# A change to a kernel

A Trainium2 kernel in raw Bass. Each change is traced through the code before it is run; then its result is given, and at the end why.

## The inputs

From the reference program:

~~~python
kernel_name = 'mk_rec_standalone_d1_rec_r8_55eb64'
_drawn_inputs = setup_inputs
def setup_inputs(seed: int=0):
    np.random.seed(seed)
    _w = jnp.asarray
    def _rec_inputs():
        import jax
        import jax.numpy as jnp
        _rk = jax.random.key(seed)
        r_x = -0.000849101 + 1.0004 * jax.random.normal(jax.random.fold_in(_rk, 1), (512, 39, 16), jnp.float32)
        return r_x
    r_x = _rec_inputs()
    def _L0_rec_setup():
        import jax, jax.numpy as jnp
        import numpy as np
        LAYER_SIZES = [128, 128, 128]
        F0 = 39
        D = 16
        B = 256
        key = jax.random.key(seed)
        ks = jax.random.split(key, 4)
        field_nums = [F0, LAYER_SIZES[0] // 2, LAYER_SIZES[1] // 2]
        x = jax.random.normal(ks[0], (B, F0, D), dtype=jnp.float32)
        W0 = jax.random.normal(ks[1], (F0 * field_nums[0], LAYER_SIZES[0]), dtype=jnp.float32) * 0.05
        W1 = jax.random.normal(ks[2], (F0 * field_nums[1], LAYER_SIZES[1]), dtype=jnp.float32) * 0.05
        W2 = jax.random.normal(ks[3], (F0 * field_nums[2], LAYER_SIZES[2]), dtype=jnp.float32) * 0.05
        b0 = jnp.zeros((LAYER_SIZES[0],), jnp.float32)
        b1 = jnp.zeros((LAYER_SIZES[1],), jnp.float32)
        b2 = jnp.zeros((LAYER_SIZES[2],), jnp.float32)
        return {'x': x, 'W0': W0, 'W1': W1, 'W2': W2, 'b0': b0, 'b1': b1, 'b2': b2}
    _L0_rec_all = _L0_rec_setup()
    _L0_rec_in = {k: v for k, v in _L0_rec_all.items() if k in ('W0', 'W1', 'W2', 'b0', 'b1', 'b2')}
    del _L0_rec_all
    return {'r_x': r_x, 'L0_rec_W0': _L0_rec_in['W0'], 'L0_rec_W1': _L0_rec_in['W1'], 'L0_rec_W2': _L0_rec_in['W2'], 'L0_rec_b0': _L0_rec_in['b0'], 'L0_rec_b1': _L0_rec_in['b1'], 'L0_rec_b2': _L0_rec_in['b2']}
def setup_inputs(seed=0):
    import zlib
    import numpy as np
    out = dict(_drawn_inputs(seed))
    spreads = {'L0_rec_b0': (0.0, 0.308), 'L0_rec_b1': (0.0, 0.481), 'L0_rec_b2': (0.0, 0.486)}
    factors = {}
    for name, (base, spread) in spreads.items():
        noise = np.random.default_rng([zlib.crc32(name.encode()), seed]).standard_normal(out[name].shape)
        drawn = base * np.exp(spread * noise) if base else spread * noise
        out[name] = jnp.asarray(drawn.astype(out[name].dtype))
    for name, factor in factors.items():
        out[name] = (out[name] * factor).astype(out[name].dtype)
    return out
~~~

## The kernel

This version passes the check below.

~~~python
from contextlib import ExitStack
import concourse.bass as bass
from concourse import mybir
F32 = mybir.dt.float32
F32R = mybir.dt.float32r
ALU = mybir.AluOpType
ACT = mybir.ActivationFunctionType
AX_X = mybir.AxisListType.X
FIELDS = 39
DIM = 16
BATCH = 512
SIZE = 128
HALF = SIZE // 2
COLS = BATCH * DIM
N = 512
BLOCKS = COLS // N
PAIRS = BLOCKS // 2
BB = N // DIM
SHIFTS = FIELDS // 2 + 1
PER = 3
T0 = -(-SHIFTS // PER)
P0 = PER * FIELDS
P0_LAST = (SHIFTS - PER * (T0 - 1)) * FIELDS
T12 = -(-FIELDS // 2)
G = 2
TILES = (T0, T12, T12)
KINDS = ("WPWP", "PWPWPPVPPV", "PPWPVPPWPV")
G12 = len(KINDS[1])
SCHEDULE = "111112100122221001212222"
ORDER_1_0 = ((1, "W"), (3, "W"), (0, "W"), (2, "W"), (6, "W"), (4, "P"), (7, "W"), (5, "P"), (8, "P"), (9, "V"))
SCHEDULE_1 = "000011111211222211212222"
RELU1_AT_1 = 4
SPLIT2_AT_1, LOW2_AT_1 = 6, 7
WHOLE_RING, RAW_RING, HI_RING, LO_RING = 4, 4, 6, 4
V_LAG = 2
WARM = 14
XREP_AT = 5
RELU0_AT = 21
RELU1_AT = 0
RELU2_AT = 3
SUM1_AT = 7
SUM2_AT = 8
assert KINDS[1][-1] == KINDS[2][-1] == "V"
def steps(schedule):
    seen, full = [0, 0, 0], []
    for c in schedule:
        layer = int(c)
        full.append((layer, seen[layer], KINDS[layer][seen[layer]]))
        seen[layer] += 1
    assert seen == [len(k) for k in KINDS]
    return full
STEP = steps(SCHEDULE)
BEGIN = {-1: [(0, g, "W") for g in range(len(KINDS[0]))],
         0: [(0, g, "W") for g in range(len(KINDS[0]))] + [(1, g, k) for g, k in ORDER_1_0],
         1: steps(SCHEDULE_1)}
def order(j):
    if isinstance(j, int):
        return [e for e in BEGIN.get(j, STEP) if 0 <= j + (1, 0, -1)[e[0]] < BLOCKS]
    return STEP
def before(kinds, j, pos):
    here = sum(e[2] in kinds for e in order(j)[:pos])
    if isinstance(j, int):
        return here + sum(e[2] in kinds for i in range(-1, j) for e in order(i))
    return before(kinds, 1, 0) + (j - 1) * sum(e[2] in kinds for e in STEP) + here
def first_of(j, layer):
    return next(g for l, g, _ in order(j) if l == layer)
def tiles_of(layer, g):
    return range(G * g, min(G * g + G, TILES[layer]))
def rows_of(layer, t):
    if layer == 0:
        return P0 if t < T0 - 1 else P0_LAST
    return 128
def weight_places():
    place, n = {}, {"split": 0, "whole": 0}
    for layer, g, kind in sorted(STEP):
        for t in tiles_of(layer, g):
            if kind != "W":
                place[layer, t] = n["split"]
                n["split"] += 1
            elif layer:
                place[layer, t] = n["whole"]
                n["whole"] += 1
            else:
                place[layer, t] = t
    return place, n["split"], n["whole"]
PLACE, N_SPLIT, N_WHOLE = weight_places()
SPLIT_TILES = [[t for l, g, k in sorted(STEP) if l == layer and k != "W" for t in tiles_of(l, g)]
               for layer in range(3)]
SPLIT_FROM = [PLACE[layer, ts[0]] for layer, ts in enumerate(SPLIT_TILES)]
SPLIT_COUNT = [len(ts) for ts in SPLIT_TILES]
SPLIT0 = [(PLACE[0, tiles_of(0, g)[0]], tiles_of(0, g)) for g, k in enumerate(KINDS[0]) if k != "W"]
FOLD = (range(0, G), range(G, T0))
assert sorted(g for g, _ in ORDER_1_0) == list(range(G12))
assert len(SPLIT0) > 0 and SPLIT_COUNT[1] <= 16 and SPLIT_COUNT[2] <= 16
def cin(nc, x, x0, w0a, w0b, w1, w2, w_rest, b, out):
    with ExitStack() as ctx:
        def sb(name, shape, dt=F32):
            return ctx.enter_context(nc.sbuf_tensor(name, shape, dt))
        def psum(name, shape):
            return ctx.enter_context(nc.psum_tensor(name, shape, F32))
        def sem(name):
            return ctx.enter_context(nc.semaphore(name))
        w0 = sb("w0", [128, T0, SIZE])
        w_whole = sb("w_whole", [128, N_WHOLE, SIZE])
        w_hi = sb("w_hi", [128, N_SPLIT, SIZE], F32R)
        w_lo = sb("w_lo", [128, N_SPLIT, SIZE], F32R)
        bias = sb("bias", [128, 3])
        xfirst = sb("xfirst", [128, 1 + T0, N])
        xshift = xfirst[0:P0, 1:1 + T0, :]
        xwide = sb("xwide", [128, 2, T12, N])
        z_whole = sb("z_whole", [128, WHOLE_RING, G, N])
        z_raw = sb("z_raw", [128, RAW_RING, G, N])
        z_hi = sb("z_hi", [128, HI_RING, G, N], F32R)
        z_lo = sb("z_lo", [128, LO_RING, G, N], F32R)
        zeros = sb("zeros", [128, N], F32R)
        direct = sb("direct", [128, 2, N])
        last = sb("last", [128, N])
        sums01 = sb("sums01", [128, BATCH])
        sums2 = sb("sums2", [128, BATCH])
        acc = [psum(f"acc{l}", [128, N]) for l in range(3)]
        h = [psum("h0", [128, N]), psum("h1", [128, N])]
        xrep_psum = psum("xrep_psum", [128, N])
        z_psum = psum("z_psum", [128, G, N])
        stage = [None, xwide[:, 1, T12 - 4:T12, :].rearrange("p a (b s) -> p (a b) s", s=SIZE),
                 xwide[:, 1, T12 - 8:T12 - 4, :].rearrange("p a (b s) -> p (a b) s", s=SIZE)]
        xsecond = xwide[:, 1, 0:1 + T0, :]
        w0_parts = z_raw[:].rearrange("p a g n -> p (a g n)")
        w0_part = [w0_parts[:, 0:2 * G * SIZE].rearrange("p (e t s) -> p e t s", e=2, s=SIZE),
                   w0_parts[:, 2 * G * SIZE:2 * T0 * SIZE].rearrange("p (e t s) -> p e t s", e=2, s=SIZE)]
        w0_in = [sem("w0_in0"), sem("w0_in1")]
        w0_folded = sem("w0_folded")
        w_staged = [None, sem("w1_staged"), sem("w2_staged")]
        w_whole_in = sem("w_whole_in")
        w_hi_made = sem("w_hi_made")
        w_lo_made = sem("w_lo_made")
        w1_lo_made = sem("w1_lo_made")
        w2_lo_made = sem("w2_lo_made")
        bias_in = sem("bias_in")
        xfirst_in = sem("xfirst_in")
        xfirst_head_in = [sem("xfirst_head_in0"), sem("xfirst_head_in1")]
        xsecond_in = [sem("xsecond_in0"), sem("xsecond_in1")]
        xw_in = [[sem(f"xw_in{p}_{g}") for g in range(G12)] for p in range(2)]
        made = {k: sem(f"z_made_{k}") for k in "WPV"}
        hi_made = sem("hi_made")
        lo_made = {"P": sem("lo_made_P"), "V": sem("lo_made_V")}
        whole_used = sem("whole_used")
        split_used = sem("split_used")
        xrep_ready = sem("xrep_ready")
        h_ready = [sem("h0_ready"), sem("h1_ready")]
        acc_read = [sem(f"acc_read{l}") for l in range(3)]
        summed = sem("summed")
        zero_set = sem("zero_set")
        zeros_made = sem("zeros_made")
        out_sent = sem("out_sent")
        def step_of(pair, par):
            return 2 * pair + 1 + par
        def slot(kinds, pair, par, pos, ring):
            j = step_of(pair, par)
            return before(kinds, j if isinstance(j, int) else 3 + par, pos) % ring
        for kinds, ring in (("W", WHOLE_RING), ("P", RAW_RING), ("PV", HI_RING), ("PV", LO_RING)):
            assert 2 * sum(e[2] in kinds for e in STEP) % ring == 0
        def place_of(j, layer):
            return [e[:2] for e in order(j)].index((layer, len(KINDS[layer]) - 1))
        def made_all(j, layer):
            at = place_of(j, layer)
            kind = order(j)[at][2]
            return made[kind], before(kind, j, at) + 1
        def ready(eng, semaphore, value):
            if not isinstance(value, int) or value > 0:
                eng.wait_ge(semaphore, value)
        def take(eng, z, hi, lo, layer, g):
            n = len(tiles_of(layer, g))
            rows = P0 if layer == 0 else 128
            if layer and g == G12 - 1:
                under = slice(HALF, 128)
                eng.tensor_tensor(lo[:, 0:n - 1, :], z[:, 0:n - 1, :], hi[:, 0:n - 1, :].bitcast(F32), ALU.subtract)
                return eng.tensor_tensor(hi[under, n - 1, :], z[under, n - 1, :], hi[under, n - 1, :].bitcast(F32),
                                         ALU.subtract)
            return eng.tensor_tensor(lo[0:rows, 0:n, :], z[0:rows, 0:n, :], hi[0:rows, 0:n, :].bitcast(F32),
                                     ALU.subtract)
        block = ctx.enter_context(nc.Block())
        @block.sync
        def _(sp):
            def load_first(j, landed, slots=range(1 + T0), tile=xfirst):
                src = bass.AP(x0.tensor, x0.offset + 128 * (1 + T0) * N * j + N * slots[0],
                              [[(1 + T0) * N, 128], [1, len(slots) * N]])
                sp.dma_start(tile[:, slots[0]:slots[-1] + 1, :], src).then_inc(landed, 16)
            def load_wide(j, half, g):
                src = bass.AP(x.tensor, x.offset + 128 * T12 * N * j + 128 * G * N * g, [[G * N, 128], [1, G * N]])
                sp.dma_start(xwide[:, half, G * g:G * (g + 1), :], src).then_inc(xw_in[half][g], 16)
            def refill(pair, par):
                j = step_of(pair, par)
                for pos, (layer, g, kind) in enumerate(order(j)):
                    if layer == 0 and g == len(KINDS[0]) - 1 and not (isinstance(j, int) and j + 2 >= BLOCKS):
                        sp.wait_ge(*made_all(j, 0))
                        load_first(j + 2, xfirst_in)
                    if layer == 2 and not (isinstance(j, int) and j + 1 >= BLOCKS):
                        sp.wait_ge(made[kind], before(kind, j, pos) + 1)
                        load_wide(j + 1, par, g)
            load_first(0, xfirst_head_in[0], range(0, 1 + G))
            sp.dma_start(w0_part[0], w0a).then_inc(w0_in[0], 16)
            sp.dma_start(w0_part[1], w0b).then_inc(w0_in[1], 16)
            load_first(0, xfirst_head_in[1], range(1 + G, 1 + 2 * G))
            sp.dma_start(bias[:], b).then_inc(bias_in, 16)
            load_first(0, xfirst_in, range(1 + 2 * G, 1 + T0))
            load_first(1, xsecond_in[0], range(0, 1 + G), xsecond)
            load_first(1, xsecond_in[1], range(1 + G, 1 + T0), xsecond)
            load_wide(0, 0, ORDER_1_0[0][0])
            sp.dma_start(w_whole[:], w_rest).then_inc(w_whole_in, 16)
            load_wide(0, 0, ORDER_1_0[1][0])
            sp.dma_start(stage[1][:, 0:SPLIT_COUNT[1], :], w1).then_inc(w_staged[1], 16)
            for g, _ in ORDER_1_0[2:]:
                load_wide(0, 0, g)
            sp.wait_ge(*made_all(-1, 0))
            load_first(2, xfirst_in)
            sp.wait_ge(*made_all(0, 0))
            for g in range(2):
                load_wide(1, 1, g)
            sp.dma_start(stage[2][:, 0:SPLIT_COUNT[2], :], w2).then_inc(w_staged[2], 16)
            for g in range(2, G12 - 4):
                load_wide(1, 1, g)
            sp.wait_ge(w1_lo_made, 1)
            sp.wait_ge(whole_used, before("W", 1, 0))
            for g in range(G12 - 2, G12):
                load_wide(1, 1, g)
            sp.wait_ge(w2_lo_made, 1)
            for g in range(G12 - 4, G12 - 2):
                load_wide(1, 1, g)
            for par in range(2):
                refill(0, par)
            with sp.Fori(1, PAIRS - 2) as pair:
                for par in range(2):
                    refill(pair, par)
            for par in range(2):
                refill(PAIRS - 2, par)
            done = BATCH - BB
            sp.wait_ge(summed, 2 * BLOCKS - 1)
            sp.dma_start(out[0:HALF, :], sums01[HALF:SIZE, :]).then_inc(out_sent, 16)
            sp.dma_start(out[HALF:SIZE, :], sums01[0:HALF, :]).then_inc(out_sent, 16)
            sp.dma_start(out[SIZE:2 * SIZE, 0:done], sums2[:, 0:done]).then_inc(out_sent, 16)
            sp.wait_ge(summed, 2 * BLOCKS)
            sp.dma_start(out[SIZE:2 * SIZE, done:BATCH], sums2[:, done:BATCH]).then_inc(out_sent, 16)
            sp.wait_ge(out_sent, 64)
        @block.vector
        def _(dve):
            def products(pair, par, pos):
                j = step_of(pair, par)
                layer, g, kind = order(j)[pos]
                n = len(tiles_of(layer, g))
                rows = P0 if layer == 0 else 128
                if layer == 0:
                    if isinstance(j, int) and j == -1:
                        if g < len(xfirst_head_in):
                            dve.wait_ge(xfirst_head_in[g], 16)
                        elif g == len(xfirst_head_in):
                            dve.wait_ge(xfirst_in, 16)
                    elif isinstance(j, int) and j == 0:
                        if g < len(xsecond_in):
                            dve.wait_ge(xsecond_in[g], 16)
                    elif g == 0:
                        dve.wait_ge(xrep_ready, j)
                        dve.wait_ge(xfirst_in, 16 * (j + 1))
                    if isinstance(j, int) and j < 1:
                        tile = xfirst if j < 0 else xsecond
                        in0 = tile[0:P0, 0:1, :].to_broadcast([P0, n, N])
                        in1 = tile[0:P0, 1 + G * g:1 + G * g + n, :]
                    else:
                        in0 = xrep_psum[0:P0, None, :].to_broadcast([P0, n, N])
                        in1 = xshift[:, G * g:G * g + n, :]
                elif layer == 1:
                    if g == first_of(j, 1):
                        dve.wait_ge(h_ready[0], 2 * (j + 1))
                    dve.wait_ge(xw_in[1 - par][g], 16 * (pair + par + 1))
                    in0 = h[0][:, None, :].to_broadcast([128, n, N])
                    in1 = xwide[:, 1 - par, G * g:G * g + n, :]
                else:
                    if g == 0:
                        dve.wait_ge(h_ready[1], 2 * j)
                    in0 = h[1][:, None, :].to_broadcast([128, n, N])
                    in1 = xwide[:, par, G * g:G * g + n, :]
                number = before(kind, j, pos)
                if kind == "W":
                    ready(dve, whole_used, number - WHOLE_RING + 1)
                    dst = z_whole[0:rows, slot("W", pair, par, pos, WHOLE_RING), 0:n, :]
                elif kind == "P":
                    ready(dve, lo_made["P"], number - RAW_RING + 1)
                    dst = z_raw[0:rows, slot("P", pair, par, pos, RAW_RING), 0:n, :]
                else:
                    ready(dve, lo_made["V"], number)
                    dst = z_psum[0:rows, 0:n, :]
                nc.vector.tensor_tensor(dst, in0, in1, ALU.mult).then_inc(made[kind], 1)
            def subtract(pair, par, pos):
                j = step_of(pair, par)
                layer, g, _ = order(j)[pos]
                number = before("PV", j, pos)
                dve.wait_ge(hi_made, number + 1)
                ready(dve, split_used, number - LO_RING + 1)
                take(nc.vector, z_psum,
                     z_hi[:, slot("PV", pair, par, pos, HI_RING)],
                     z_lo[:, slot("PV", pair, par, pos, LO_RING)], layer, g).then_inc(lo_made["V"], 1)
            def sum_direct(j, half):
                dve.wait_ge(acc_read[1], j + 1)
                nc.vector.tensor_reduce(sums01[:, bass.ds(BB * j, BB)],
                                        direct[:, half, :].rearrange("p (b d) -> p b d", d=DIM),
                                        AX_X, ALU.add).then_inc(summed, 1)
            def sum_last(j):
                dve.wait_ge(acc_read[2], j + 1)
                nc.vector.tensor_reduce(sums2[:, bass.ds(BB * j, BB)],
                                        last[:].rearrange("p (b d) -> p b d", d=DIM),
                                        AX_X, ALU.add).then_inc(summed, 1)
            def step(pair, par):
                j = step_of(pair, par)
                late = []
                if (not isinstance(j, int) or j > 1) and order(j - 1)[-1][2] == "V":
                    late.append((V_LAG - 1, pair + par - 1, 1 - par, len(order(j - 1)) - 1))
                for pos, (layer, g, kind) in enumerate(order(j)):
                    while late and (kind == "V" or pos > late[0][0]):
                        subtract(*late.pop(0)[1:])
                    if pos == SUM1_AT and not (isinstance(j, int) and j < 1):
                        sum_direct(j - 1, par)
                    if pos == SUM2_AT and not (isinstance(j, int) and j < 2):
                        sum_last(j - 2)
                    if isinstance(j, int) and j == 1 and pos == LOW2_AT_1:
                        a, n = SPLIT_FROM[2], SPLIT_COUNT[2]
                        dve.wait_ge(w_hi_made, len(SPLIT0) + 2)
                        nc.vector.tensor_tensor(w_lo[:, a:a + n, :], stage[2][:, 0:n, :],
                                                w_hi[:, a:a + n, :].bitcast(F32), ALU.subtract).then_inc(w2_lo_made, 1)
                    products(pair, par, pos)
                    if kind == "V":
                        late.append((pos + V_LAG, pair, par, pos))
                kept = order(j)[-1][2] == "V" and not (isinstance(j, int) and j == 0)
                for p in late[:-1] if kept else late:
                    subtract(*p[1:])
            def fold(k):
                ts = FOLD[k]
                dve.wait_ge(w0_in[k], 16)
                nc.vector.tensor_tensor(w0[:, ts[0]:ts[-1] + 1, :], w0_part[k][:, 0], w0_part[k][:, 1],
                                        ALU.add).then_inc(w0_folded, 1)
            zero = z_whole[:, WHOLE_RING - 1, 0, :]
            nc.vector.memset(zero, 0.0).then_inc(zero_set, 1)
            dve.wait_ge(zero_set, 1)
            nc.vector.tensor_copy(zeros[:], zero).then_inc(zeros_made, 1)
            dve.wait_ge(zeros_made, 1)
            products(-1, 0, 0)
            fold(0)
            fold(1)
            for pos in range(1, len(order(-1))):
                products(-1, 0, pos)
            step(-1, 1)
            for par in range(2):
                step(0, par)
            with dve.Fori(1, PAIRS - 1) as pair:
                for par in range(2):
                    step(pair, par)
            for par in range(2):
                step(PAIRS - 1, par)
            subtract(PAIRS - 1, 1, len(order(BLOCKS)) - 1)
            sum_last(BLOCKS - 1)
        @block.gpsimd
        def _(pool):
            def subtract(pair, par, pos):
                j = step_of(pair, par)
                layer, g, _ = order(j)[pos]
                number = before("PV", j, pos)
                pool.wait_ge(hi_made, number + 1)
                ready(pool, split_used, number - LO_RING + 1)
                take(nc.gpsimd, z_raw[:, slot("P", pair, par, pos, RAW_RING)],
                     z_hi[:, slot("PV", pair, par, pos, HI_RING)],
                     z_lo[:, slot("PV", pair, par, pos, LO_RING)], layer, g).then_inc(lo_made["P"], 1)
            def step(pair, par):
                j = step_of(pair, par)
                for pos, (layer, g, kind) in enumerate(order(j)):
                    if kind == "P":
                        subtract(pair, par, pos)
            def split(raw, a, n, rows, hi_count):
                pool.wait_ge(w_hi_made, hi_count)
                return nc.gpsimd.tensor_tensor(w_lo[0:rows, a:a + n, :], raw, w_hi[0:rows, a:a + n, :].bitcast(F32),
                                               ALU.subtract)
            for i, (a, ts) in enumerate(SPLIT0):
                split(w0[0:P0, ts[0]:ts[-1] + 1, :], a, len(ts), P0, i + 1).then_inc(w_lo_made, 1)
            split(stage[1][:, 0:SPLIT_COUNT[1], :], SPLIT_FROM[1], SPLIT_COUNT[1], 128,
                  len(SPLIT0) + 1).then_inc(w1_lo_made, 1)
            step(-1, 1)
            for par in range(2):
                step(0, par)
            with pool.Fori(1, PAIRS - 1) as pair:
                for par in range(2):
                    step(pair, par)
            for par in range(2):
                step(PAIRS - 1, par)
        @block.tensor
        def _(pe):
            def contract(pair, par, pos):
                j = step_of(pair, par)
                layer, g, kind = order(j)[pos]
                ts = tiles_of(layer, g)
                last_g = g == len(KINDS[layer]) - 1
                first_g = g == first_of(j, layer)
                dst = acc[layer][:, :]
                number = before(kind, j, pos)
                def matmul(w, z, t, first, final):
                    rows = rows_of(layer, t)
                    place = t if w is w0 else PLACE[layer, t] - (SPLIT_FROM[1] if w is stage[1] else 0)
                    return nc.tensor.matmul(dst, w[0:rows, place, :], z[0:rows, t - G * g, :],
                                            start=first and first_g and t == G * g,
                                            stop=final and t == TILES[layer] - 1)
                if first_g:
                    if layer == 2 and isinstance(j, int) and j == 1:
                        pe.wait_ge(w2_lo_made, 1)
                    ready(pe, acc_read[layer], j + (1, 0, -1)[layer])
                if kind == "W":
                    pe.wait_ge(made["W"], number + 1)
                    z = z_whole[:, slot("W", pair, par, pos, WHOLE_RING)]
                    w = w0 if layer == 0 else w_whole
                    if layer == 1 and isinstance(j, int) and j == 0 and g == first_of(j, 1):
                        pe.wait_ge(w_whole_in, 16)
                    if layer and KINDS[layer][g] != "W":
                        pe.wait_ge(w_staged[1], 16)
                        w = stage[1]
                    for t in ts:
                        mm = matmul(w, z, t, True, True)
                    mm.then_inc(whole_used, 1)
                    return
                if isinstance(j, int) and (layer, j) == (0, 1):
                    pe.wait_ge(w_lo_made, len(SPLIT0))
                if isinstance(j, int) and (layer, j) == (1, 0):
                    pe.wait_ge(w1_lo_made, 1)
                pe.wait_ge(hi_made, before("PV", j, pos) + 1)
                hi = z_hi[:, slot("PV", pair, par, pos, HI_RING)]
                stacked = ts[-1] if layer and last_g else None
                ts = [t for t in ts if t != stacked]
                for t in ts:
                    matmul(w_hi, hi, t, True, False)
                for t in ts:
                    matmul(w_lo, hi, t, False, False)
                pe.wait_ge(lo_made[kind], number + 1)
                lo = z_lo[:, slot("PV", pair, par, pos, LO_RING)]
                for t in ts:
                    mm = matmul(w_hi, lo, t, False, stacked is None)
                if stacked is not None:
                    matmul(w_hi, hi, stacked, False, False)
                    mm = matmul(w_lo, hi, stacked, False, True)
                mm.then_inc(split_used, 1)
            def step(pair, par):
                for pos in range(len(order(step_of(pair, par)))):
                    contract(pair, par, pos)
            pe.wait_ge(zeros_made, 1)
            for _ in range(WARM):
                nc.tensor.matmul(acc[2][:, :], zeros[:, 0:SIZE], zeros[:], start=True, stop=True)
            pe.wait_ge(w0_folded, 1)
            contract(-1, 0, 0)
            pe.wait_ge(w0_folded, 2)
            for pos in range(1, len(order(-1))):
                contract(-1, 0, pos)
            step(-1, 1)
            for par in range(2):
                step(0, par)
            with pe.Fori(1, PAIRS - 1) as pair:
                for par in range(2):
                    step(pair, par)
            for par in range(2):
                step(PAIRS - 1, par)
        @block.scalar
        def _(act):
            def high_part(pair, par, pos):
                j = step_of(pair, par)
                layer, g, kind = order(j)[pos]
                n = len(tiles_of(layer, g))
                rows = P0 if layer == 0 else 128
                act.wait_ge(made[kind], before(kind, j, pos) + 1)
                ready(act, split_used, before("PV", j, pos) - HI_RING + 1)
                if kind == "P":
                    src = z_raw[0:rows, slot("P", pair, par, pos, RAW_RING), 0:n, :]
                else:
                    src = z_psum[0:rows, 0:n, :]
                nc.scalar.copy(z_hi[0:rows, slot("PV", pair, par, pos, HI_RING), 0:n, :], src).then_inc(hi_made, 1)
            def relu(dst, src, layer, rows):
                return nc.scalar.activation(dst, src, ACT.Relu, bias=bias[rows, layer:layer + 1])
            def wait_acc(layer, j):
                at = place_of(j, layer)
                if order(j)[at][2] == "W":
                    act.wait_ge(whole_used, before("W", j, at) + 1)
                else:
                    act.wait_ge(split_used, before("PV", j, at) + 1)
            def copy_xrep(j):
                act.wait_ge(xfirst_in, 16 * (j + 1))
                if not isinstance(j, int) or j > 1:
                    act.wait_ge(*made_all(j - 1, 0))
                nc.scalar.copy(xrep_psum[0:P0, :], xfirst[0:P0, 0, :]).then_inc(xrep_ready, 1)
            def relu0(j, half):
                wait_acc(0, j)
                if not isinstance(j, int) or j >= 0:
                    act.wait_ge(*made_all(j, 1))
                a = acc[0]
                relu(h[0][0:HALF, :], a[0:HALF, :], 0, slice(0, HALF)).then_inc(h_ready[0], 1)
                relu(h[0][HALF:, :], a[0:HALF, :], 0, slice(0, HALF)).then_inc(h_ready[0], 1)
                relu(direct[HALF:, half, :], a[HALF:, :], 0, slice(HALF, SIZE)).then_inc(acc_read[0], 1)
            def relu1(j, half):
                wait_acc(1, j - 1)
                if not isinstance(j, int) or j > 1:
                    act.wait_ge(*made_all(j - 1, 2))
                a = acc[1]
                relu(h[1][0:HALF, :], a[HALF:, :], 1, slice(HALF, SIZE)).then_inc(h_ready[1], 1)
                relu(h[1][HALF:, :], a[HALF:, :], 1, slice(HALF, SIZE)).then_inc(h_ready[1], 1)
                relu(direct[0:HALF, half, :], a[0:HALF, :], 1, slice(0, HALF)).then_inc(acc_read[1], 1)
            def relu2(j):
                wait_acc(2, j - 1)
                relu(last[:], acc[2][:, :], 2, slice(0, SIZE)).then_inc(acc_read[2], 1)
            def step(pair, par):
                j = step_of(pair, par)
                def has(low, high):
                    return not isinstance(j, int) or low <= j <= high
                for pos, (layer, g, kind) in enumerate(order(j)):
                    if pos == XREP_AT and has(2, BLOCKS - 2):
                        copy_xrep(j)
                    if pos == RELU0_AT and has(1, BLOCKS - 2):
                        relu0(j, par)
                    if pos == (RELU1_AT_1 if isinstance(j, int) and j == 1 else RELU1_AT) and has(1, BLOCKS):
                        relu1(j, par)
                    if pos == RELU2_AT and has(2, BLOCKS):
                        relu2(j)
                    if isinstance(j, int) and j == 1 and pos == SPLIT2_AT_1:
                        split_layer(2)
                    if kind != "W":
                        high_part(pair, par, pos)
                if isinstance(j, int) and j == 0:
                    copy_xrep(1)
                    relu0(j, par)
            def split(raw, a, n, rows):
                nc.scalar.copy(w_hi[0:rows, a:a + n, :], raw).then_inc(w_hi_made, 1)
            def split_layer(layer):
                act.wait_ge(w_staged[layer], 16)
                split(stage[layer][:, 0:SPLIT_COUNT[layer], :], SPLIT_FROM[layer], SPLIT_COUNT[layer], 128)
            act.wait_ge(w0_folded, 2)
            for a, ts in SPLIT0:
                split(w0[0:P0, ts[0]:ts[-1] + 1, :], a, len(ts), P0)
            act.wait_ge(bias_in, 16)
            relu0(-1, 0)
            split_layer(1)
            step(-1, 1)
            for par in range(2):
                step(0, par)
            with act.Fori(1, PAIRS - 1) as pair:
                for par in range(2):
                    step(pair, par)
            for par in range(2):
                step(PAIRS - 1, par)
            relu2(BLOCKS + 1)
def kernel(r_x, L0_rec_W0, L0_rec_W1, L0_rec_W2, L0_rec_b0, L0_rec_b1, L0_rec_b2):
    import numpy as np
    import concourse.bacc as bacc
    from concourse.bass_utils import run_bass_kernel_spmd
    x = np.asarray(r_x).transpose(1, 0, 2).reshape(FIELDS, BLOCKS, N).transpose(1, 0, 2)
    w0 = np.asarray(L0_rec_W0).reshape(FIELDS, FIELDS, SIZE)
    w0a = np.zeros((128, T0, SIZE), np.float32)
    w0b = np.zeros((128, T0, SIZE), np.float32)
    f = np.arange(FIELDS)
    for s in range(SHIFTS):
        g = (f + s) % FIELDS
        rows = FIELDS * (s // T0) + f
        w0a[rows, s % T0] = w0[f, g]
        if s:
            w0b[rows, s % T0] = w0[g, f]
    pairs = [(t, T12 + t if t < T12 - 1 else t) for t in range(T12)]
    def tiled(w):
        w = w.reshape(FIELDS, HALF, SIZE)
        return w[pairs].reshape(T12, 128, SIZE).transpose(1, 0, 2)
    def some(w, layer, whole):
        return w[:, [t for g, k in enumerate(KINDS[layer]) if (k == "W") == whole for t in tiles_of(layer, g)]]
    def swapped(w):
        return np.concatenate([w[..., HALF:], w[..., :HALF]], axis=-1)
    w1 = tiled(swapped(np.asarray(L0_rec_W1)))
    w2 = tiled(np.asarray(L0_rec_W2))
    x0 = np.zeros((BLOCKS, 128, 1 + T0, N), np.float32)
    for a in range(PER):
        x0[:, FIELDS * a:FIELDS * (a + 1), 0] = x
        for t in range(T0):
            x0[:, FIELDS * a:FIELDS * (a + 1), 1 + t] = x[:, (f + T0 * a + t) % FIELDS]
    arrays = {
        "x": np.repeat(x[:, pairs].reshape(BLOCKS, G12, G, 2, N).transpose(0, 1, 3, 2, 4), HALF, axis=2),
        "x0": x0,
        "w0a": np.stack([w0a[:, :G], w0b[:, :G]], axis=1),
        "w0b": np.stack([w0a[:, G:], w0b[:, G:]], axis=1),
        "w1": some(w1, 1, False),
        "w2": some(w2, 2, False),
        "w_rest": np.concatenate([some(w1, 1, True), some(w2, 2, True)], axis=1),
        "b": np.stack([np.asarray(L0_rec_b0), swapped(np.asarray(L0_rec_b1)), np.asarray(L0_rec_b2)], axis=1),
    }
    arrays = {k: np.ascontiguousarray(v) for k, v in arrays.items()}
    nc = bacc.Bacc("TRN2", target_bir_lowering=False, num_devices=1,
                   dynamic_dma_scratch_size=1024)
    args = [nc.dram_tensor(k, v.shape, F32, kind="ExternalInput").ap() for k, v in arrays.items()]
    out = nc.dram_tensor("out", (2 * SIZE, BATCH), F32, kind="ExternalOutput").ap()
    cin(nc, *args, out)
    r = run_bass_kernel_spmd(nc, [arrays], core_ids=[0])
    return np.ascontiguousarray(r.results[0]["out"].T)
~~~

## The check

Each version is built for the chip and then run in the instruction-level simulator with its race detector on. The run must end, and the outputs must be finite and agree with the reference within bounds. A version can fail by a data race, a semaphore race, a deadlock, NaN or inf, wrong values, a read of memory that it has not written, or a refusal by the build. The simulator fills memory that was never written with NaN and refuses most reads of bytes that still belong to an earlier tile.

## Change 1, to the kernel above

~~~diff
--- before.py
+++ after.py
@@ -27,10 +27,10 @@
 KINDS = ("WPWP", "PWPWPPVPPV", "PPWPVPPWPV")
 G12 = len(KINDS[1])
 SCHEDULE = "111112100122221001212222"
-ORDER_1_0 = ((1, "W"), (3, "W"), (0, "W"), (2, "W"), (6, "W"), (4, "P"), (7, "W"), (5, "P"), (8, "P"), (9, "V"))
-SCHEDULE_1 = "000011111211222211212222"
-RELU1_AT_1 = 4
-SPLIT2_AT_1, LOW2_AT_1 = 6, 7
+ORDER_0 = "00W 01W 02W 03W 11W 13W 10W 12W 16W 14P 17W 15P 18P 19V"
+ORDER_1 = ("00W 01W 22W 27W 02W 03W 20P 10P 11W 21P 12P 23P 13W 14P 24V 15P 16V 25P 17P 18P 19V "
+           "26P 28P 29V")
+SPLIT2_AT_1 = 2
 WHOLE_RING, RAW_RING, HI_RING, LO_RING = 4, 4, 6, 4
 V_LAG = 2
 WARM = 14
@@ -51,8 +51,8 @@
     return full
 STEP = steps(SCHEDULE)
 BEGIN = {-1: [(0, g, "W") for g in range(len(KINDS[0]))],
-         0: [(0, g, "W") for g in range(len(KINDS[0]))] + [(1, g, k) for g, k in ORDER_1_0],
-         1: steps(SCHEDULE_1)}
+         0: [(int(e[0]), int(e[1]), e[2]) for e in ORDER_0.split()],
+         1: [(int(e[0]), int(e[1]), e[2]) for e in ORDER_1.split()]}
 def order(j):
     if isinstance(j, int):
         return [e for e in BEGIN.get(j, STEP) if 0 <= j + (1, 0, -1)[e[0]] < BLOCKS]
@@ -90,7 +90,8 @@
 SPLIT_COUNT = [len(ts) for ts in SPLIT_TILES]
 SPLIT0 = [(PLACE[0, tiles_of(0, g)[0]], tiles_of(0, g)) for g, k in enumerate(KINDS[0]) if k != "W"]
 FOLD = (range(0, G), range(G, T0))
-assert sorted(g for g, _ in ORDER_1_0) == list(range(G12))
+assert sorted(e[:2] for e in BEGIN[1]) == sorted(e[:2] for e in STEP)
+assert sorted(e[:2] for e in BEGIN[0]) == sorted(e[:2] for e in STEP if e[0] < 2)
 assert len(SPLIT0) > 0 and SPLIT_COUNT[1] <= 16 and SPLIT_COUNT[2] <= 16
 def cin(nc, x, x0, w0a, w0b, w1, w2, w_rest, b, out):
     with ExitStack() as ctx:
@@ -205,19 +206,20 @@
             load_first(0, xfirst_in, range(1 + 2 * G, 1 + T0))
             load_first(1, xsecond_in[0], range(0, 1 + G), xsecond)
             load_first(1, xsecond_in[1], range(1 + G, 1 + T0), xsecond)
-            load_wide(0, 0, ORDER_1_0[0][0])
+            wide = [g for layer, g, _ in order(0) if layer == 1]
+            load_wide(0, 0, wide[0])
             sp.dma_start(w_whole[:], w_rest).then_inc(w_whole_in, 16)
-            load_wide(0, 0, ORDER_1_0[1][0])
+            load_wide(0, 0, wide[1])
             sp.dma_start(stage[1][:, 0:SPLIT_COUNT[1], :], w1).then_inc(w_staged[1], 16)
-            for g, _ in ORDER_1_0[2:]:
+            for g in wide[2:]:
                 load_wide(0, 0, g)
             sp.wait_ge(*made_all(-1, 0))
-            load_first(2, xfirst_in)
+            load_first(2, xfirst_head_in[0], range(0, 1 + G))
+            load_first(2, xfirst_head_in[1], range(1 + G, 1 + 2 * G))
+            sp.dma_start(stage[2][:, 0:SPLIT_COUNT[2], :], w2).then_inc(w_staged[2], 16)
+            load_first(2, xfirst_in, range(1 + 2 * G, 1 + T0))
             sp.wait_ge(*made_all(0, 0))
-            for g in range(2):
-                load_wide(1, 1, g)
-            sp.dma_start(stage[2][:, 0:SPLIT_COUNT[2], :], w2).then_inc(w_staged[2], 16)
-            for g in range(2, G12 - 4):
+            for g in range(G12 - 4):
                 load_wide(1, 1, g)
             sp.wait_ge(w1_lo_made, 1)
             sp.wait_ge(whole_used, before("W", 1, 0))
@@ -257,6 +259,13 @@
                     elif isinstance(j, int) and j == 0:
                         if g < len(xsecond_in):
                             dve.wait_ge(xsecond_in[g], 16)
+                    elif isinstance(j, int) and j == 1:
+                        if g == 0:
+                            dve.wait_ge(xrep_ready, 1)
+                        if g < len(xfirst_head_in):
+                            dve.wait_ge(xfirst_head_in[g], 32)
+                        elif g == len(xfirst_head_in):
+                            dve.wait_ge(xfirst_in, 32)
                     elif g == 0:
                         dve.wait_ge(xrep_ready, j)
                         dve.wait_ge(xfirst_in, 16 * (j + 1))
@@ -274,7 +283,7 @@
                     in0 = h[0][:, None, :].to_broadcast([128, n, N])
                     in1 = xwide[:, 1 - par, G * g:G * g + n, :]
                 else:
-                    if g == 0:
+                    if g == first_of(j, 2):
                         dve.wait_ge(h_ready[1], 2 * j)
                     in0 = h[1][:, None, :].to_broadcast([128, n, N])
                     in1 = xwide[:, par, G * g:G * g + n, :]
@@ -320,11 +329,6 @@
                         sum_direct(j - 1, par)
                     if pos == SUM2_AT and not (isinstance(j, int) and j < 2):
                         sum_last(j - 2)
-                    if isinstance(j, int) and j == 1 and pos == LOW2_AT_1:
-                        a, n = SPLIT_FROM[2], SPLIT_COUNT[2]
-                        dve.wait_ge(w_hi_made, len(SPLIT0) + 2)
-                        nc.vector.tensor_tensor(w_lo[:, a:a + n, :], stage[2][:, 0:n, :],
-                                                w_hi[:, a:a + n, :].bitcast(F32), ALU.subtract).then_inc(w2_lo_made, 1)
                     products(pair, par, pos)
                     if kind == "V":
                         late.append((pos + V_LAG, pair, par, pos))
@@ -370,6 +374,9 @@
             def step(pair, par):
                 j = step_of(pair, par)
                 for pos, (layer, g, kind) in enumerate(order(j)):
+                    if isinstance(j, int) and j == 1 and pos == SPLIT2_AT_1:
+                        split(stage[2][:, 0:SPLIT_COUNT[2], :], SPLIT_FROM[2], SPLIT_COUNT[2], 128,
+                              len(SPLIT0) + 2).then_inc(w2_lo_made, 1)
                     if kind == "P":
                         subtract(pair, par, pos)
             def split(raw, a, n, rows, hi_count):
@@ -405,8 +412,6 @@
                                             start=first and first_g and t == G * g,
                                             stop=final and t == TILES[layer] - 1)
                 if first_g:
-                    if layer == 2 and isinstance(j, int) and j == 1:
-                        pe.wait_ge(w2_lo_made, 1)
                     ready(pe, acc_read[layer], j + (1, 0, -1)[layer])
                 if kind == "W":
                     pe.wait_ge(made["W"], number + 1)
@@ -421,10 +426,12 @@
                         mm = matmul(w, z, t, True, True)
                     mm.then_inc(whole_used, 1)
                     return
-                if isinstance(j, int) and (layer, j) == (0, 1):
+                if isinstance(j, int) and (layer, j) == (0, 2):
                     pe.wait_ge(w_lo_made, len(SPLIT0))
                 if isinstance(j, int) and (layer, j) == (1, 0):
                     pe.wait_ge(w1_lo_made, 1)
+                if isinstance(j, int) and (layer, j) == (2, 1):
+                    pe.wait_ge(w2_lo_made, 1)
                 pe.wait_ge(hi_made, before("PV", j, pos) + 1)
                 hi = z_hi[:, slot("PV", pair, par, pos, HI_RING)]
                 stacked = ts[-1] if layer and last_g else None
@@ -483,7 +490,10 @@
                 else:
                     act.wait_ge(split_used, before("PV", j, at) + 1)
             def copy_xrep(j):
-                act.wait_ge(xfirst_in, 16 * (j + 1))
+                if isinstance(j, int) and j == 1:
+                    act.wait_ge(xfirst_head_in[0], 32)
+                else:
+                    act.wait_ge(xfirst_in, 16 * (j + 1))
                 if not isinstance(j, int) or j > 1:
                     act.wait_ge(*made_all(j - 1, 0))
                 nc.scalar.copy(xrep_psum[0:P0, :], xfirst[0:P0, 0, :]).then_inc(xrep_ready, 1)
@@ -515,7 +525,7 @@
                         copy_xrep(j)
                     if pos == RELU0_AT and has(1, BLOCKS - 2):
                         relu0(j, par)
-                    if pos == (RELU1_AT_1 if isinstance(j, int) and j == 1 else RELU1_AT) and has(1, BLOCKS):
+                    if pos == RELU1_AT and has(1, BLOCKS):
                         relu1(j, par)
                     if pos == RELU2_AT and has(2, BLOCKS):
                         relu2(j)
@@ -524,8 +534,8 @@
                     if kind != "W":
                         high_part(pair, par, pos)
                 if isinstance(j, int) and j == 0:
+                    relu0(j, par)
                     copy_xrep(1)
-                    relu0(j, par)
             def split(raw, a, n, rows):
                 nc.scalar.copy(w_hi[0:rows, a:a + n, :], raw).then_inc(w_hi_made, 1)
             def split_layer(layer):
~~~

### Trace

1. Hunks in order.
 - `ORDER_0`, `ORDER_1` replace the old orders. `RELU1_AT_1` and `LOW2_AT_1` go, and `SPLIT2_AT_1` becomes 2.
 - `BEGIN[0]` and `BEGIN[1]` are parsed from the strings. The new asserts compare only `e[:2]`.
 - SP: block 2 of x0 is loaded in three parts (`xfirst_head_in[0]`, `[1]`, `xfirst_in`), and `w2` goes to `stage[2]` earlier.
 - DVE: new waits at j=1 for layer 0. Layer 2 waits `h_ready[1]` at `first_of(j, 2)`. The low part of w2 leaves DVE.
 - Pool: takes that subtract, incrementing `w2_lo_made`.
 - PE: the `w_lo_made` wait moves to (0, 2), and the `w2_lo_made` wait moves to the first split groups of layer 2 at j=1.
 - ACT: `copy_xrep(1)` waits `xfirst_head_in[0]` and follows `relu0`. `relu1` is at position 0 for j=1 too.

2. Orders. `ORDER_0` lists the same groups and kinds as before. `ORDER_1` has 00W 01W 02W 03W, while `KINDS[0]` is "WPWP". Groups 01 and 03 therefore change from P to W at j=1. Counts at j=1: W is 8 (00, 01, 22, 27, 02, 03, 11, 13), P is 12, V is 4. Counts in `STEP`: W 6, P 14, V 4. The asserts drop the kind, so the build accepts this. Who relies on equal counts is taken up in step 6.

3. SP and memory. T0=7, T12=20. `xsecond` is xwide half 1 slots 0..7, `stage[2]` is slots 12..15, `stage[1]` is 16..19. Does the earlier `w2` load hit `xsecond`? No, the slots are disjoint. `load_wide(1, 1, g)` for g 0..5 fills slots 0..11, behind `sp.wait_ge(*made_all(0, 0))`. Groups 8, 9 wait `w1_lo_made` and `whole_used`, and groups 6, 7 wait `w2_lo_made`. Block 2 overwrites `xfirst` after `made_all(-1, 0)`, when DVE has finished its four reads. Semaphores: the heads reach 32 and `xfirst_in` reaches 32 for block 2, then 48 for block 3, as `16 * (j + 1)` at j=2 asks. The first 16 of each was waited by DVE before the second load was issued, so increments cannot mix.

4. Split of w2. ACT runs `split_layer(2)` at position 2 after `w_staged[2]`. Pool waits `w_hi_made` at `len(SPLIT0) + 2`, then subtracts two SBUF operands, which is legal for Pool. PE's first layer-2 groups 22W, 27W use `w_whole`, and 20P waits `w2_lo_made`. With layer 0 whole at j=1, the first `w_hi` use in layer 0 is j=2, which carries the `w_lo_made` wait. Closed.

5. j=0 and j=1 progress. At the end of j=0 ACT does `relu0(0)`, then `copy_xrep(1)`, then `relu1(1)` at position 0, needing 19V of j=0. DVE subtracts that V at the end of j=0, since `kept` is false there. DVE's 00W waits `xrep_ready` 1 and 22W waits `h_ready[1]` 2; both arrive. `relu0(1)` at position 21 waits `made_all(1, 1)`, and 19V stands at position 20, so it is made first. With integer j, `before` sums the real orders, so j=1 and j=2 use matching numbers.

6. The Fori loop. `pair` is no integer there, so `before` takes its other return: `before(kinds, 1, 0) + (j - 1) * sum(e[2] in kinds for e in STEP) + here`. For j=3 this charges j=1 and j=2 at the `STEP` count each. True P total over those two steps is 12+14=26, but the formula gives 28. So every P number in the loop is 2 too high. PV: true 16+18=34, formula 36, also 2 too high. W: true 8+6=14, formula 12, 2 too low. V is exact. In the passing code `steps(SCHEDULE_1)` took kinds from `KINDS`, so the two agreed. Does `slot` disagree too? It uses `before(kinds, 3 + par, pos)` with an integer, so slots are right; only wait values are wrong.

7. First trip, j=3. `STEP` starts 10P 11W 12P 13W. Let a be the true P count before 10P, and q the true PV number of 29V from j=2.
 - DVE position 0, 10P: waits `lo_made["P"]` at a+2-4+1 = a-1, which can come. `made["P"]` becomes a+1.
 - DVE position 1, 11W: its `whole_used` wait is 2 low.
 - DVE position 2: `late` holds 29V with threshold V_LAG-1 = 1, so `subtract` runs before 12P. It is called with symbolic pair and waits `hi_made` at (q+2)+1 = q+3.
 - ACT has copied 29V, so `hi_made` is q+1. Reaching q+3 needs high parts of 10P and 12P.
 - ACT position 0: `high_part` of 10P does `act.wait_ge(made[kind], before(kind, j, pos) + 1)`, which is a+3. Only a+1 are made, and DVE makes the next P, 12P, after the blocked subtract.
 DVE waits for ACT and ACT waits for DVE. Can another engine raise `hi_made` or `made["P"]`? No: `hi_made` is incremented only in ACT's `high_part`, `made` only in DVE's `products`. The cycle holds on every schedule.

8. Does ACT reach that point? `relu1(3)` waits `split_used` two above 19V of j=2; 26P and 28P supply those two. PE then stops at 29V for `lo_made["V"]`, or at 10P for `hi_made`. Neither frees the cycle.

9. Does the low W wait race before the hang? 11W of j=3 reuses the slot of W number w-4, which is 00W of j=2 (then 22W, 02W, 27W follow). Before it, 10P waited `h_ready[0]`, which follows `relu0(2)`, which waits for PE's 03P contraction. MATMULs complete in program order (the Trainium skill's TensorE page), so 00W's read is done. 13W is never reached. No race shows before the stop.

10. Weighing. Setup, j=0, j=1 and j=2 hold in every place traced. The first loop trip is certain to block, because `before` assumes that j=1 has the kinds of `STEP` while `ORDER_1` has two fewer P. The W shortfall is a possible race only on trips that are never reached. The forecast is a deadlock at j=3.

Verdict before the run: it deadlocks (chance of passing: 3 in 100).

### Result

The version deadlocked.

~~~text
DeadlockException: Deadlock detected!
simulate(): machine quiescent with 11 timeline(s) still parked — deadlock:
  Core 0: ACT waits for DVE, DVE waits for ACT.
  The program has branches, so an instruction said to be still to come may never run.
  Core 0: ACT is stuck at I-3192 (FusedRegOps, just before kernel.py:483): z_made_P (Sem137) is 30 and must be >= 32. DVE I-621 (TensorTensor, kernel.py:300) adds 1 on each pass of its loop, and DVE is stuck in that loop at I-641; 45 more instructions would add to it.
  Core 0: DVE is stuck at I-641 (RegisterAlu, just before kernel.py:177): hi_made (Sem139) is 38 and must be >= 40. ACT I-2734 (TensorCopy, kernel.py:483) would add 1, but comes 1 instruction after I-3192, where ACT is stuck; 59 more instructions would add to it.
  Core 0: PL is stuck at I-1179 (RegisterAlu, just before kernel.py:180): hi_made (Sem139) is 38 and must be >= 41. ACT I-2734 (TensorCopy, kernel.py:483) would add 1, but comes 1 instruction after I-3192, where ACT is stuck; 59 more instructions would add to it.
  Core 0: PE is stuck at I-1817 (Matmult, kernel.py:411): lo_made_V (Sem141) is 8 and must be >= 9. DVE I-644 (TensorTensor, kernel.py:178) would add 1, but comes 2 instructions after I-641, where DVE is stuck; 14 more instructions would add to it.
  Core 0: SP is stuck at I
~~~

## Trying a fix

Steps 6 and 7 found this. True P before 10P is 29, so z_made_P is 30 where ACT asks 32; hi_made is 38 while DVE asks 40 and Pool 41. The repair can count from j=2, the first step with STEP's kinds, inside before, which every wait shares.

~~~diff
--- before.py
+++ after.py
@@ -62,5 +62,5 @@
     if isinstance(j, int):
         return here + sum(e[2] in kinds for i in range(-1, j) for e in order(i))
-    return before(kinds, 1, 0) + (j - 1) * sum(e[2] in kinds for e in STEP) + here
+    return before(kinds, 2, 0) + (j - 2) * sum(e[2] in kinds for e in STEP) + here
 def first_of(j, layer):
     return next(g for l, g, _ in order(j) if l == layer)
~~~

The base now sums j=-1, 0 and 1 from their real orders, and every symbolic step, including j-1 = 2 on the first trip, has STEP's kinds. P, PV and W waits become exact, so the W shortfall goes too. slot needs no edit, since two STEP steps fill whole rings. The remaining risk is a race the deadlock hid in the loop or tail, but those keep the passing kernel's order and x0 counts still reach 16 * (j + 1). Chance of passing: 92 in 100.

The patched version passed the check.

The run confirms that the group-count waits fit the real orders from the first loop trip to the end, with no hidden race; the patched version was not run on a chip. It cures the fault and gives up nothing of the change. One phrase is too wide: "which every wait shares". Waits such as `dve.wait_ge(h_ready[1], 2 * j)` do not use `before`. The new asserts still compare only `e[:2]`; an assert that no step from the closed form's base on, here j=2, has an entry in `BEGIN` would state the rule in the code.

## Why change 1 failed

The rule comes from the code's arithmetic: a closed form of base plus steps times a fixed count is exact for every later step only if each step that it counts from its base on has that count. Before the change `steps(SCHEDULE_1)` took its kinds from `KINDS`, so step 1 had the counts of `STEP`. A chip would be expected to hang on the same unsatisfiable waits, which the Trainium skill's page on debugging hangs lists as a cause; not run.

The trace in hindsight. Steps 6 and 7 decided it, and the result bears them out. Step 8 left PE's place open between 29V and 10P; the message shows it waiting for `lo_made_V` 9 at 8, which is 29V of j=2 (1+4+4 = 9). The W shortfall of steps 6 and 9 (12 counted, 14 true) is a second effect of the same line; the patched version counts 14 and does not have it. No step rested on left-out lines.

To carry over. When a start-up step's order changes the kind of a group, recount every closed-form number that assumes all steps have the steady counts, and compare it with the true sum at the first loop trip. An assert that compares only `e[:2]` does not see the kind.
